# A change to a kernel

A Trainium2 kernel in raw Bass. Each change is traced through the code before it is run; then its result is given, and at the end why.

## The inputs

From the reference program:

~~~python
kernel_name = 'mk_conv_preact_d1_conv_nhwc768_8fdda3'
_drawn_inputs = setup_inputs
def setup_inputs(seed: int = 0):
    np.random.seed(seed)
    _w = jnp.asarray
    def _rec_inputs():
        import jax
        import jax.numpy as jnp
        _gk = jax.random.key(seed)
        x = 7.572e-06 + 1 * jax.random.normal(jax.random.fold_in(_gk, 1), (64, 14, 14, 768), jnp.float32)
        return x
    x = _rec_inputs()
    def _L0_conv_setup():
        import jax, jax.numpy as jnp
        import numpy as np
        B, H, W = (64, 14, 14)
        DIM, NH, LORA = (768, 12, 4)
        HD = DIM // NH
        key = jax.random.key(seed)
        ks = jax.random.split(key, 12)
        s = 0.02
        return {'x': jax.random.normal(ks[0], (B, H, W, DIM), dtype=jnp.float32), 'qkv_w': jax.random.normal(ks[1], (3 * DIM, DIM), dtype=jnp.float32) * s, 'qkv_b': jax.random.normal(ks[2], (3 * DIM,), dtype=jnp.float32) * s, 'proj_w': jax.random.normal(ks[3], (DIM, DIM), dtype=jnp.float32) * s, 'proj_b': jax.random.normal(ks[4], (DIM,), dtype=jnp.float32) * s, 'la_q': jax.random.normal(ks[5], (LORA, DIM), dtype=jnp.float32) * s, 'lb_q': jax.random.normal(ks[6], (DIM, LORA), dtype=jnp.float32) * s, 'la_v': jax.random.normal(ks[7], (LORA, DIM), dtype=jnp.float32) * s, 'lb_v': jax.random.normal(ks[8], (DIM, LORA), dtype=jnp.float32) * s, 'rel_pos_h': jax.random.normal(ks[9], (2 * H - 1, HD), dtype=jnp.float32) * s, 'rel_pos_w': jax.random.normal(ks[10], (2 * W - 1, HD), dtype=jnp.float32) * s}
    _L0_conv_all = _L0_conv_setup()
    _L0_conv_in = {k: v for k, v in _L0_conv_all.items() if k in ('qkv_w', 'qkv_b', 'proj_w', 'proj_b', 'la_q', 'lb_q', 'la_v', 'lb_v', 'rel_pos_h', 'rel_pos_w', )}
    del _L0_conv_all
    return {
        "x": x,
        "L0_conv_qkv_w": _L0_conv_in["qkv_w"],
        "L0_conv_qkv_b": _L0_conv_in["qkv_b"],
        "L0_conv_proj_w": _L0_conv_in["proj_w"],
        "L0_conv_proj_b": _L0_conv_in["proj_b"],
        "L0_conv_la_q": _L0_conv_in["la_q"],
        "L0_conv_lb_q": _L0_conv_in["lb_q"],
        "L0_conv_la_v": _L0_conv_in["la_v"],
        "L0_conv_lb_v": _L0_conv_in["lb_v"],
        "L0_conv_rel_pos_h": _L0_conv_in["rel_pos_h"],
        "L0_conv_rel_pos_w": _L0_conv_in["rel_pos_w"],
    }
def setup_inputs(seed=0):
    import zlib
    import numpy as np
    out = dict(_drawn_inputs(seed))
    spreads = {}
    factors = {'L0_conv_qkv_b': 5.121,
     'L0_conv_proj_b': 2.778,
     'L0_conv_la_q': 8.0,
     'L0_conv_lb_q': 8.0,
     'L0_conv_la_v': 8.0,
     'L0_conv_lb_v': 8.0,
     'L0_conv_rel_pos_h': 8.0,
     'L0_conv_rel_pos_w': 8.0}
    for name, (base, spread) in spreads.items():
        noise = np.random.default_rng([zlib.crc32(name.encode()), seed]).standard_normal(out[name].shape)
        drawn = base * np.exp(spread * noise) if base else spread * noise
        out[name] = jnp.asarray(drawn.astype(out[name].dtype))
    for name, factor in factors.items():
        out[name] = (out[name] * factor).astype(out[name].dtype)
    return out
~~~

## The kernel

This version passes the check below. Parts that the changes do not touch are left out, as marked.

~~~python
from contextlib import ExitStack
import concourse.bass as bass
from concourse import mybir
F32 = mybir.dt.float32
F16 = mybir.dt.float16
U32 = mybir.dt.uint32
ALU = mybir.AluOpType
ACT = mybir.ActivationFunctionType
AX = mybir.AxisListType
RMAX = bass.bass_isa.ReduceOp.max
B, H, W, C = 64, 14, 14, 768
NH, HD = 12, 64
LORA = 4
GROUPS = 32
EPS = 1e-5
PAIRS = B // 2
TOK = H * W
HALF = TOK // 2
NT = 2 * TOK
CT = C // 128
HP = NH // 2
GP = C // GROUPS // CT
SW = H * 2 * HP
RC = 3
RCH = (H + RC - 1) // RC
REL_ONE = 4096.0
REL_EXP = float(8.0 / REL_ONE)
SCALE = HD ** -0.5
PHASE1 = [("Q", 0, 0), ("S", 1, 5, 1), ("T", 1, 5, 0), ("N", 1, 5, 1), ("P", 1, 4, 1),
          ("Q", 0, 1), ("Q", 0, 2), ("P", 1, 5, 0), ("T", 1, 5, 1), ("Q", 0, 3), ("P", 1, 5, 1), ("Q", 0, 4),
          ("Q", 0, 5), ("Y", 1, 0), ("R", 0, 0), ("Y", 1, 1), ("Z", 1, 0), ("R", 0, 1),
          ("Y", 1, 2), ("Z", 1, 1), ("R", 0, 2), ("Y", 1, 3), ("Z", 1, 2), ("R", 0, 3), ("R", 0, 4),
          ("K", 0, 0), ("Z", 1, 3), ("Y", 1, 4), ("Y", 1, 5), ("Z", 1, 4),
          ("S", 0, 0, 0), ("N", 0, 0, 0), ("V", 0, 0), ("Z", 1, 5), ("VX", 0, 0)]
NEXT = {
    "pe": [("", "X0 X1", "", "X2"), ("", "X3 X4", "", "X5"), ("", "G0", "", "G1"), ("", "", "", ""), ("", "", "", "")],
    "act": [("", "X0 X1", "", "X2"), ("", "X3 X4", "", "X5"), ("", "", "", "G1"), ("", "H0", "", ""),
            ("H1", "H2", "", "")],
    "dve": [("", "", "X0 X1", "X2"), ("", "", "X3 X4", "X5 M0"), ("", "G0", "", "G1"), ("H0", "", "H1", ""),
# ... lines 40 to 43 left out
    for hp in range(1, HP):
# ... lines 45 to 54 left out
MIDDLE = PHASE1 + phase2("pe")
ACT_ORDER = PHASE1 + phase2("act")
DVE_ORDER = [PHASE1[1], PHASE1[0]] + PHASE1[2:] + phase2("dve")
RING_KINDS = ("Q", "K", "V", "VX", "R", "Y", "Z", "X", "G")
RING_STEPS = [s for s in MIDDLE if s[0] in RING_KINDS]
PER_PAIR = {"Q": 6, "K": 6, "V": 6, "VX": 6, "R": RCH, "Y": 6, "Z": 6, "X": 6, "G": 2}
def ring_bank(step):
    n = RING_STEPS.index(step)
    return (n + (n >= RING_STEPS.index(("Q", 0, 2))) + (n >= RING_STEPS.index(("Q", 0, 4)))) % 3
def ring_before(order, before, n):
    bank = ring_bank(order[n])
    for s in reversed(order[:n]):
        if s[0] in RING_KINDS and ring_bank(s) == bank:
            return s, 0
    for s in reversed(before):
        if s[0] in RING_KINDS and ring_bank(s) == bank:
            return s, 1
    return None, 0
class Turn:
    def __init__(self, q, par, half):
        self.q, self.par, self.half = q, par, half
    def of(self, old):
        if old == 0:
            return self
        if self.par == 0:
            return Turn(self.q - old, 1, self.half - (1 if old == 1 else 0))
        return Turn(self.q - old, 0, self.half + (1 if old == -1 else 0))
def wait(eng, sem, per, q, k):
    if isinstance(q, int):
        if per * q + k > 0:
            eng.wait_ge(sem, per * q + k)
    else:
        eng.wait_ge(sem, q * per + k)
def walk(eng, steps, middle, loop_pairs):
    first = [s for s in middle if s[1] != 1]
    last = [s for s in middle if s[1] != -1]
    lead = [s for s in middle if s[1] == -1]
    tail = [s for s in middle if s[1] == 1]
    steps("lead", lead, [], Turn(-1, 1, -1))
    steps("first", first, lead, Turn(0, 0, 0))
    with eng.Fori(0, loop_pairs // 2) as it:
        steps("loop", middle, middle, Turn(it * 2 + 1, 1, it))
        steps("loop", middle, middle, Turn(it * 2 + 2, 0, it + 1))
    n = loop_pairs + 1
    steps("last", last, middle, Turn(n, n % 2, n // 2))
    steps("tail", tail, last, Turn(n + 1, (n + 1) % 2, (n + 1) // 2))
def build(nc, x, qkv_w, qkv_b, proj_w, proj_b, la_q, lb_q, la_v, lb_v, rel_h, rel_w, out, pairs=PAIRS):
    V, A, T, G = nc.vector, nc.scalar, nc.tensor, nc.gpsimd
    with ExitStack() as keep:
        def sb(stack, name, shape, dt):
            return stack.enter_context(nc.sbuf_tensor(name, shape, dt))
# ... lines 106 to 110 left out
        ident = sb(keep, "ident", [128, 128], F32)
# ... lines 112 to 121 left out
        x_in = [keep.enter_context(nc.semaphore(f"x_in{i}")) for i in range(2)]
# ... lines 123 to 126 left out
def prepare(nc, g):
    V, A, T, G, sb = g["V"], g["A"], g["T"], g["G"], g["sb"]
    w_hi, w_lo, rt_hi, rt_lo, onehot = g["w_hi"], g["w_lo"], g["rt_hi"], g["rt_lo"], g["onehot"]
    ident, gmean, bias, pw, inv = g["ident"], g["gmean"], g["bias"], g["pw"], g["inv"]
    NR = 2 * H - 1
    with ExitStack() as own:
# ... lines 133 to 145 left out
        ring = own.enter_context(nc.psum_tensor("prep_ring", [128, 4, 512], F32))
        lora_ps = own.enter_context(nc.psum_tensor("lora_ps", [128, 4, 512], F32))
        sem = lambda name: own.enter_context(nc.semaphore(name))
# ... lines 149 to 154 left out
        turned, hi_made, lo_made = sem("turned"), sem("hi_made"), sem("lo_made")
# ... lines 156 to 159 left out
        @block.sync
        def _(sp):
            sp.dma_start(la[:, 0, :], g["la_q"]).then_inc(lora_in, 16)
            sp.dma_start(la[:, 1, :], g["la_v"]).then_inc(lora_in, 16)
            sp.dma_start(lbT[:, 0, :], g["lb_q"].rearrange("c r -> r c"),
                         allow_slow_non_contiguous=True).then_inc(lora_in, 16)
            sp.dma_start(lbT[:, 1, :], g["lb_v"].rearrange("c r -> r c"),
                         allow_slow_non_contiguous=True).then_inc(lora_in, 16)
            for i, src in ((0, g["qkv_w"][0:C]), (1, g["qkv_w"][C:2 * C]), (3, g["proj_w"]),
                           (2, g["qkv_w"][2 * C:3 * C])):
                sp.dma_start(stage[:, CT * i:CT * i + CT, :],
                             src.rearrange("(j p) c -> p j c", p=128)).then_inc(w_in[i], 16)
            sp.dma_start(g["x_sb"][:, 0], g["x_rows"][0]).then_inc(g["x_in"][0], 16)
        @block.scalar
        def _(act):
            act.dma_start(bias[:, 0:18], g["qkv_b"].rearrange("(j p) -> p j", p=128),
                          allow_slow_non_contiguous=True).then_inc(small_in, 16)
            act.dma_start(bias[:, 18:24], g["proj_b"].rearrange("(j p) -> p j", p=128),
                          allow_slow_non_contiguous=True).then_inc(small_in, 16)
            for copy in range(2):
                act.dma_start(rel[:, 0, copy, :], g["rel_h"]).then_inc(small_in, 16)
                act.dma_start(rel[:, 1, copy, :], g["rel_w"]).then_inc(small_in, 16)
            act.wait_ge(scaled, 1)
            for n, (grp, t, j0) in enumerate(turns):
                act.wait_ge(turned, n + 1)
                A.activation(w_hi[:, t, 128 * j0:128 * j0 + 384], ring[:, n % 4, 0:384], ACT.Copy,
                             scale=inv[:, grp:grp + 1]).then_inc(hi_made, 1)
            act.wait_ge(rel_ps_done, 1)
            for ax in range(2):
                A.activation(rel16[:, 0, ax, :], lora_ps[:, ax, 0:TOK], ACT.Copy,
                             scale=inv[:, 4:5]).then_inc(rel_hi_made, 1)
        @block.gpsimd
        def _(pool):
            count = [0]
            def step(ins):
                count[0] += 1
                ins.then_inc(pool_step, 1)
                pool.wait_ge(pool_step, count[0])
            step(G.memset(ident[:, :], 0.0))
            step(G.affine_select(out=ident[:, :], in_=ident[:, :], compare_op=ALU.not_equal, fill=1.0, base=0,
                                 pattern=[[-1, 128]], channel_multiplier=1))
            step(G.memset(gmean[:, :], 1.0 / GP))
            view = gmean[:, :].rearrange("p (a b) -> p a b", b=GP)
            step(G.affine_select(out=view, in_=view, compare_op=ALU.is_ge, fill=0.0, base=0,
                                 pattern=[[-GP, 128 // GP], [0, GP]], channel_multiplier=1))
            step(G.affine_select(out=view, in_=view, compare_op=ALU.is_ge, fill=0.0, base=GP - 1,
                                 pattern=[[GP, 128 // GP], [0, GP]], channel_multiplier=-1))
            step(G.memset(pick[:, :, :], 0.0))
            step(G.affine_select(out=pick[:, :, :], in_=pick[:, :, :], compare_op=ALU.not_equal, fill=1.0,
                                 base=1 - H, pattern=[[-1, H], [1, H]], channel_multiplier=1))
            step(G.memset(onehot[:, :], 0.0))
            for quad in range(4):
                view = onehot[:, :].rearrange("p (h w) -> p h w", h=H)
                pattern = [[-1, H], [0, W]] if quad % 2 == 0 else [[0, H], [-1, W]]
                for part in range(2):
                    step(G.affine_select(out=view, in_=view, compare_op=ALU.not_equal, fill=REL_ONE,
                                         base=-(32 * quad + 16 * part), pattern=pattern, channel_multiplier=1))
            step(G.memset(mask[:, :], 0.0))
            for at in range(16, 128, 16):
                step(G.affine_select(out=mask[:, :], in_=mask[:, :], compare_op=ALU.is_ge,
                                     fill=float(at // 16 % 2), base=at - 1, pattern=[[0, 1]],
                                     channel_multiplier=-1))
            G.memset(mx[:, :], 0.0).then_inc(consts_made, 1)
            pool.wait_ge(maxima, 1)
            G.partition_all_reduce(top[:, :], mx[:, :], 128, RMAX).then_inc(reduced, 1)
        @block.vector
        def _(dve):
            count = [0]
            def step(ins):
                count[0] += 1
                ins.then_inc(dve_step, 1)
                dve.wait_ge(dve_step, count[0])
# ... lines 232 to 235 left out
            def maximum(i):
                V.tensor_reduce(mx[:, i:i + 1], stage[:, CT * i:CT * i + CT, :], AX.XY, ALU.max,
                                apply_absolute_value=True)
# ... lines 239 to 259 left out
            step(V.tensor_tensor(mx[:, 0:3], mx[:, 0:3], bmx[:, 0:3], ALU.max))
            V.tensor_scalar(mx[:, :], mx[:, :], 1e-30, None, ALU.max).then_inc(maxima, 1)
            dve.wait_ge(reduced, 1)
            step(V.tensor_tensor(pw[:, :].bitcast(U32), top[:, :].bitcast(U32), expo[:, :], ALU.bitwise_and))
# ... lines 264 to 275 left out
            for n, (grp, t, j0) in enumerate(turns):
                dve.wait_ge(hi_made, n + 1)
                V.scalar_tensor_tensor(w_lo[:, t, 128 * j0:128 * j0 + 384], ring[:, n % 4, 0:384],
                                       inv[:, grp:grp + 1], w_hi[:, t, 128 * j0:128 * j0 + 384],
                                       ALU.mult, ALU.subtract).then_inc(lo_made, 1)
            for ax in range(2):
                dve.wait_ge(rel_hi_made, ax + 1)
                V.scalar_tensor_tensor(rel16[:, 1, ax, :], lora_ps[:, ax, 0:TOK], inv[:, 4:5],
                                       rel16[:, 0, ax, :], ALU.mult, ALU.subtract).then_inc(rel_lo_made, 1)
            dve.wait_ge(rel_lo_made, 2)
            for part, table in enumerate((rt_hi, rt_lo)):
# ... lines 287 to 291 left out
        @block.tensor
        def _(pe):
            pe.wait_ge(lora_in, 16 * 4)
            for n, j in enumerate(lora_tiles):
                if n >= 2:
                    pe.wait_ge(merged, n - 1)
                which, jj = n // CT, n % CT
                for half in range(2):
                    last = T.matmul(lora_ps[:, 2 * (n % 2) + half, 0:384],
                                    lbT[:, which, 128 * jj:128 * jj + 128],
                                    la[:, which, 384 * half:384 * half + 384], start=True, stop=True)
                last.then_inc(lora_done, 1)
            pe.wait_ge(merged, 12)
            pe.wait_ge(small_in, 16 * 6)
            pe.wait_ge(pool_step, 7)
            for ax in range(2):
                last = T.matmul(lora_ps[:, ax, 0:TOK], rel[:, ax, :, :].rearrange("r c d -> r (c d)"),
                                pick[:, :, :].rearrange("r a b -> r (a b)"), start=True, stop=True)
            last.then_inc(rel_ps_done, 1)
            pe.wait_ge(w_in[1], 16)
            pe.wait_ge(w_in[3], 16)
            for n, (grp, t, j0) in enumerate(turns):
                if n >= 4:
                    pe.wait_ge(lo_made, n - 3)
                for i in range(3):
                    if grp < 3:
                        src = stage[:, j0 + i, :].rearrange("p (a b) -> p b a", b=CT)[:, t, :]
                    else:
                        src = stage[:, j0 + i, 128 * t:128 * t + 128]
                    last = T.transpose(ring[:, n % 4, 128 * i:128 * i + 128], src, ident[:, :])
                last.then_inc(turned, 1)
def attend(nc, g, pairs):
    V, A, T, G, sb = g["V"], g["A"], g["T"], g["G"], g["sb"]
    w_hi, w_lo, rt_hi, rt_lo = g["w_hi"], g["w_lo"], g["rt_hi"], g["rt_lo"]
    onehot = g["onehot"]
    ident, gmean, bias = g["ident"], g["gmean"], g["bias"]
# ... lines 328 to 331 left out
    with ExitStack() as own:
        S = lambda name, shape, dt: sb(own, name, shape, dt)
        sem = lambda name: own.enter_context(nc.semaphore(name))
# ... lines 335 to 337 left out
        q_hi = S("q_hi", [128, HP, NT], F16)
        q_lo = S("q_lo", [128, HP, NT], F16)
        qw_hi = S("qw_hi", [128, HP, W, 2 * H], F16)
        qw_lo = S("qw_lo", [128, HP, W, 2 * H], F16)
        k_hi = S("k_hi", [128, 2, NT], F16)
        k_lo = S("k_lo", [128, 2, NT], F16)
        rel_sb = S("rel_sb", [128, HP, NT], F16)
        rel_q = S("rel_q", [128, HP, NT], F16)
        rel_part = S("rel_part", [128, 2, RC * SW], F16)
        vT = S("vT", [128, 2, NT], F32)
        v_hi = S("v_hi", [HALF, 2, 4, 128], F16)
        v_lo = S("v_lo", [HALF, 2, 4, 128], F16)
        prob = S("prob", [HALF, 2, 2, 2, TOK], F32)
        pT_hi = S("pT_hi", [HALF, 2, 2, 2 * TOK], F16)
        pT_lo = S("pT_lo", [HALF, 2, 2, 2 * TOK], F16)
        o_hi = S("o_hi", [128, HP, NT], F16)
        o_lo = S("o_lo", [128, HP, NT], F16)
        yT = S("yT", [128, 2, NT], F32)
        y_sb = S("y_sb", [HALF, 2, 4, 128], F32)
        row_max = S("row_max", [HALF, 2, 4], F32)
        neg_max = S("neg_max", [HALF, 2, 4], F32)
        row_sum = S("row_sum", [HALF, 2, 4], F32)
        row_inv = S("row_inv", [HALF, 2, 4], F32)
        stats = S("stats", [128, 2, CT, 6], F32)
        mean_var = S("mean_var", [128, 2, 2], F32)
        mean = S("mean", [128, 2], F32)
        spread = S("spread", [128, 2], F32)
        var_eps = S("var_eps", [128, 2], F32)
        rstd = S("rstd", [128, 2], F32)
        minus_half = S("minus_half", [128, 2], F32)
        ring = own.enter_context(nc.psum_tensor("ring", [128, 3, 512], F32))
        score = own.enter_context(nc.psum_tensor("score", [128, 2, 512], F32))
        pT = own.enter_context(nc.psum_tensor("pT", [128, 2, 512], F32))
        o_ps = own.enter_context(nc.psum_tensor("o_ps", [128, 512], F32))
        y_out = [sem("y_out0"), sem("y_out1")]
        rel_copied = sem("rel_copied")
        y_sb_free = sem("y_sb_free")
        done = {k: sem(f"done_{k}") for k in RING_KINDS}
        read = {k: sem(f"read_{k}") for k in RING_KINDS}
        hi_made = {k: sem(f"hi_made_{k}") for k in ("Q", "K", "VX", "R")}
        scores_done, neg_max_made, exps_done, probs_ready = (
            sem("scores_done"), sem("neg_max_made"), sem("exps_done"), sem("probs_ready"))
        pT_done, pT_hi_made, pT_lo_made = sem("pT_done"), sem("pT_hi_made"), sem("pT_lo_made")
        pv_done, o_hi_made, o_lo_made = sem("pv_done"), sem("o_hi_made"), sem("o_lo_made")
        row_max_made, row_inv_made = sem("row_max_made"), sem("row_inv_made")
        minus_half_made = sem("minus_half_made")
        stats_made, dev_made, rstd_made = sem("stats_made"), sem("dev_made"), sem("rstd_made")
        group_in, normed, xn_hi_made, xn_lo_made = sem("group_in"), sem("normed"), sem("xn_hi_made"), sem("xn_lo_made")
        block = own.enter_context(nc.Block())
        @block.sync
        def _(sp):
            def load(turn):
                q = turn.q
                if not (isinstance(q, int) and q < 2):
                    wait(sp, read["Z"], 6, q - 2, 6)
                sp.dma_start(x_sb[:, turn.par], x_rows[q]).then_inc(x_in[turn.par], 16)
            def store(turn, m):
                wait(sp, read["Z"], 6, turn.q, m + 1)
                sp.dma_start(out_rows[turn.q][:, :, 128 * m:128 * m + 128],
                             y_sb[:, m % 2]).then_inc(y_out[m % 2], 16)
            def copy_rel(turn):
                wait(sp, read["R"], RCH, turn.q, RCH)
                for head in range(2):
                    for ax in range(2):
                        at = 64 * head + 32 * ax
                        sp.dma_start(rel_q[at:at + 32],
                                     rel_sb[64 * ax + 32 * head:64 * ax + 32 * head + 32]).then_inc(rel_copied, 16)
            def steps(phase, order, before, turn):
                if phase not in ("lead", "first"):
                    for m in range(3):
                        store(turn.of(1), m)
                if phase not in ("lead", "tail"):
                    copy_rel(turn)
                if phase not in ("lead", "first"):
                    for m in range(3, 6):
                        store(turn.of(1), m)
                if phase not in ("lead", "last", "tail"):
                    load(turn.of(-1))
                if phase not in ("lead", "tail"):
                    if phase != "first":
                        for slot in range(2):
                            wait(sp, y_out[slot], 48, turn.q, 0)
                    sp.sem_inc(y_sb_free, 1)
            walk(sp, steps, MIDDLE, pairs - 2)
            for slot in range(2):
                sp.wait_ge(y_out[slot], 16 * 3 * pairs)
        @block.tensor
        def _(pe):
            def steps(phase, order, before, turn):
                for n, step in enumerate(order):
                    kind, old, k = step[:3]
                    t = turn.of(old)
                    if kind in RING_KINDS:
                        bank = ring_bank(step)
                        s, ago = ring_before(order, before, n)
                        if s is not None:
                            wait(pe, read[s[0]], PER_PAIR[s[0]], turn.q - ago - s[1], s[2] + 1)
                    if kind in ("Q", "K", "V"):
                        j = CT * "QKV".index(kind) + k
                        for c in range(CT):
                            if kind == "Q" and k == 0 and c % 2 == 0:
                                wait(pe, xn_lo_made, 3, t.q, c // 2 + 1)
                            for part, (w, xx) in enumerate(((w_hi, xn_hi), (w_hi, xn_lo), (w_lo, xn_hi))):
                                last = T.matmul(ring[:, bank, 0:NT], w[:, c, 128 * j:128 * j + 128],
# ... lines 442 to 444 left out
                    elif kind == "VX":
                        wait(pe, read["V"], 6, t.q, k + 1)
                        for i in range(4):
                            last = T.transpose(ring[0:HALF, bank, 128 * i:128 * i + 128],
                                               vT[:, k % 2, HALF * i:HALF * i + HALF], ident[:, :])
                        last.then_inc(done[kind], 1)
                    elif kind == "R":
                        if k == 0:
                            wait(pe, read["Q"], 6, t.q, 6)
                        T.matmul(ring[:, bank, 0:2], w_hi[:, 0, 0:128], w_hi[:, 0, 0:2], start=True, stop=True)
                        for i, row in enumerate(range(RC * k, min(RC * k + RC, H))):
# ... lines 456 to 467 left out
                    elif kind == "S":
                        unit = 2 * k + step[3]
                        if unit == 0:
                            wait(pe, rel_copied, 64, t.q, 64)
                        wait(pe, read["K"], 6, t.q, k + 1)
                        wait(pe, exps_done, 12, t.q, unit)
                        c0 = TOK * step[3]
                        keys = slice(c0, c0 + TOK)
                        for half in range(2):
                            qs = slice(c0 + HALF * half, c0 + HALF * half + HALF)
                            to = slice(TOK * half, TOK * half + TOK)
                            for part, (qq, kk) in enumerate(((q_hi, k_hi[:, k % 2, keys]), (q_lo, k_hi[:, k % 2, keys]),
                                                             (q_hi, k_lo[:, k % 2, keys]), (rel_q, onehot))):
                                for head in range(2):
                                    rows = slice(64 * head, 64 * head + 64)
                                    last = T.matmul(score[0:HALF, head, to], qq[rows, k, qs], kk[rows, :],
                                                    start=(part == 0), stop=(part == 3))
                        last.then_inc(scores_done, 1)
                    elif kind == "T":
                        unit = 2 * k + step[3]
                        wait(pe, probs_ready, 12, t.q, unit + 1)
                        wait(pe, pT_lo_made, 12, t.q, unit)
                        for head in range(2):
                            for kh in range(2):
                                for half in range(2):
                                    at = TOK * kh + HALF * half
                                    last = T.transpose(pT[0:HALF, head, at:at + HALF],
                                                       prob[:, step[3], head, half, HALF * kh:HALF * kh + HALF],
                                                       ident[0:HALF, 0:HALF])
                        last.then_inc(pT_done, 1)
                    elif kind == "P":
                        unit = 2 * k + step[3]
                        wait(pe, pT_lo_made, 12, t.q, unit + 1)
                        wait(pe, read["VX"], 6, t.q, k + 1)
                        if step[3] == 0:
                            wait(pe, o_lo_made, 6, t.q, k)
                        c0 = TOK * step[3]
                        for kh in range(2):
                            for part, (vv, pp) in enumerate(((v_hi, pT_hi), (v_hi, pT_lo), (v_lo, pT_hi))):
                                for head in range(2):
                                    rows = slice(64 * head, 64 * head + 64)
                                    last = T.matmul(o_ps[rows, c0:c0 + TOK], vv[:, k % 2, 2 * step[3] + kh, rows],
                                                    pp[:, step[3], head, TOK * kh:TOK * kh + TOK],
                                                    start=(kh == 0 and part == 0), stop=(kh == 1 and part == 2))
                        last.then_inc(pv_done, 1)
                    elif kind == "Y":
                        if k == 0:
                            wait(pe, o_lo_made, 6, t.q, 6)
                        j = 3 * CT + k
                        for c in range(HP):
                            for part, (w, oo) in enumerate(((w_hi, o_hi), (w_hi, o_lo), (w_lo, o_hi))):
                                last = T.matmul(ring[:, bank, 0:NT], w[:, c, 128 * j:128 * j + 128], oo[:, c, :],
                                                start=(c == 0 and part == 0), stop=(c == HP - 1 and part == 2))
                        last.then_inc(done[kind], 1)
                    elif kind == "Z":
                        wait(pe, read["Y"], 6, t.q, k + 1)
                        for i in range(4):
                            last = T.transpose(ring[0:HALF, bank, 128 * i:128 * i + 128],
                                               yT[:, k % 2, HALF * i:HALF * i + HALF], ident[:, :])
                        last.then_inc(done[kind], 1)
                    elif kind == "X":
                        if k == 0:
                            wait(pe, x_in[t.par], 16, t.half, 16)
                        for i in range(4):
                            src = x_sb[:, t.par, i, :].rearrange("p (a b) -> p b a", b=CT)[:, k, :]
                            last = T.transpose(ring[:, bank, HALF * i:HALF * i + HALF], src, ident[0:HALF, 0:HALF])
                        last.then_inc(done[kind], 1)
                    elif kind == "G":
                        wait(pe, group_in, 2, t.q, k + 1)
                        src = mean_var[:, :, 0] if k == 0 else spread[:, :]
                        T.matmul(ring[:, bank, 0:2], gmean[:, :], src, start=True, stop=True).then_inc(done[kind], 1)
            walk(pe, steps, MIDDLE, pairs - 2)
        @block.scalar
        def _(act):
            def steps(phase, order, before, turn):
                for step in order:
# ... lines 544 to 546 left out
                    if kind in ("Q", "K"):
                        wait(act, done[kind], 6, t.q, k + 1)
                        j = CT * "QK".index(kind) + k
                        to = q_hi[:, k, :] if kind == "Q" else k_hi[:, k % 2, :]
# ... lines 551 to 555 left out
                    elif kind == "V":
                        wait(act, done[kind], 6, t.q, k + 1)
                        A.activation(vT[:, k % 2, :], ring[:, bank, 0:NT], ACT.Copy).then_inc(read["V"], 1)
                    elif kind == "VX":
                        wait(act, done[kind], 6, t.q, k + 1)
                        if not (phase == "first" and k < 2):
                            wait(act, pv_done, 12, t.q, 2 * k - 2)
                        A.activation(v_hi[:, k % 2].rearrange("p a b -> p (a b)"), ring[0:HALF, bank, :],
                                     ACT.Copy).then_inc(hi_made[kind], 1)
                    elif kind == "R":
                        wait(act, done[kind], RCH, t.q, k + 1)
                        wait(act, read["R"], RCH, t.q, max(k - 1, 0))
                        n = SW * min(RC, H - RC * k)
                        A.activation(rel_part[:, k % 2, 0:n], ring[:, bank, 0:n], ACT.Copy,
                                     scale=rel_hi_scale[:, :]).then_inc(hi_made[kind], 1)
                    elif kind == "N":
                        unit = 2 * k + step[3]
                        wait(act, neg_max_made, 12, t.q, unit + 1)
                        for i in range(4):
                            head, half = i // 2, i % 2
                            last = A.activation(prob[:, step[3], head, half, :],
                                                score[0:HALF, head, TOK * half:TOK * half + TOK], ACT.Exp,
                                                bias=neg_max[:, step[3], i:i + 1], scale=exp_scale[0:HALF, :],
                                                accum_out=row_sum[:, step[3], i:i + 1])
                        last.then_inc(exps_done, 1)
                    elif kind == "T":
                        unit = 2 * k + step[3]
                        wait(act, pT_done, 12, t.q, unit + 1)
                        if not (phase == "first" and unit < 2):
                            wait(act, pv_done, 12, t.q, unit - 1)
                        A.activation(pT_hi[:, step[3]], pT[0:HALF, :, 0:2 * TOK], ACT.Copy).then_inc(pT_hi_made, 1)
                    elif kind == "P" and step[3] == 1:
                        wait(act, pv_done, 12, t.q, 2 * k + 2)
                        A.activation(o_hi[:, k, :], o_ps[:, 0:NT], ACT.Identity,
                                     bias=bias[:, 2 * CT + k:2 * CT + k + 1]).then_inc(o_hi_made, 1)
                    elif kind == "Y":
                        wait(act, done[kind], 6, t.q, k + 1)
                        if k >= 2:
                            wait(act, done["Z"], 6, t.q, k - 1)
                        A.activation(yT[:, k % 2, :], ring[:, bank, 0:NT], ACT.Identity,
                                     bias=bias[:, 3 * CT + k:3 * CT + k + 1],
                                     scale=y_scale[:, :]).then_inc(read["Y"], 1)
                    elif kind == "X":
                        wait(act, done[kind], 6, t.q, k + 1)
                        if k == 0:
                            wait(act, xn_lo_made, 3, t.q, 0)
                        A.activation(xT[:, k, :], ring[:, bank, 0:NT], ACT.Copy).then_inc(read["X"], 1)
                    elif kind == "H":
                        wait(act, normed, 3, t.q, k + 1)
                        two = slice(2 * k, 2 * k + 2)
                        A.activation(xn_hi[:, t.par, two], xT[:, two, :], ACT.Copy).then_inc(xn_hi_made, 1)
            walk(act, steps, ACT_ORDER, pairs - 2)
        @block.gpsimd
        def _(pool):
            def steps(phase, order, before, turn):
                for step in order:
                    if step[0] == "G" and step[2] == 1:
                        t = turn.of(step[1])
                        wait(pool, read["G"], 2, t.q, 2)
                        G.tensor_tensor(rstd[:, :], var_eps[:, :], minus_half[:, :], ALU.pow).then_inc(rstd_made, 1)
                    elif step[0] == "H":
                        t = turn.of(step[1])
                        wait(pool, xn_hi_made, 3, t.q, step[2] + 1)
                        two = slice(2 * step[2], 2 * step[2] + 2)
                        G.tensor_tensor(xn_lo[:, t.par, two], xT[:, two, :], xn_hi[:, t.par, two],
                                        ALU.subtract).then_inc(xn_lo_made, 1)
            G.memset(minus_half[:, :], -0.5).then_inc(minus_half_made, 1)
            pool.wait_ge(minus_half_made, 1)
            walk(pool, steps, ACT_ORDER, pairs - 2)
        @block.vector
        def _(dve):
            def steps(phase, order, before, turn):
                for n, step in enumerate(order):
                    kind, old, k = step[:3]
                    t = turn.of(old)
                    bank = ring_bank(step) if kind in RING_KINDS else 0
# ... lines 632 to 642 left out
                    elif kind == "VX":
                        wait(dve, hi_made[kind], 6, t.q, k + 1)
                        V.tensor_tensor(v_lo[:, k % 2].rearrange("p a b -> p (a b)"), ring[0:HALF, bank, :],
                                        v_hi[:, k % 2].rearrange("p a b -> p (a b)"),
                                        ALU.subtract).then_inc(read[kind], 1)
                    elif kind == "R":
                        wait(dve, hi_made[kind], RCH, t.q, k + 1)
# ... lines 650 to 663 left out
                    elif kind == "S":
                        unit = 2 * k + step[3]
                        wait(dve, scores_done, 12, t.q, unit + 1)
                        V.tensor_reduce(row_max[:, step[3], :],
                                        score[0:HALF, :, 0:2 * TOK].rearrange("p a (b k) -> p a b k", b=2),
                                        AX.X, ALU.max).then_inc(row_max_made, 1)
                        wait(dve, row_max_made, 12, t.q, unit + 1)
                        V.tensor_scalar(neg_max[:, step[3], :], row_max[:, step[3], :], neg_scale[0:HALF, :], None,
                                        ALU.mult).then_inc(neg_max_made, 1)
                    elif kind == "N":
                        unit = 2 * k + step[3]
                        wait(dve, exps_done, 12, t.q, unit + 1)
                        V.reciprocal(row_inv[:, step[3], :], row_sum[:, step[3], :]).then_inc(row_inv_made, 1)
                        wait(dve, row_inv_made, 12, t.q, unit + 1)
                        for i in range(4):
                            pr = prob[:, step[3], i // 2, i % 2, :]
                            last = V.tensor_scalar(pr, pr, row_inv[:, step[3], i:i + 1], None, ALU.mult)
                        last.then_inc(probs_ready, 1)
                    elif kind == "T":
                        unit = 2 * k + step[3]
                        wait(dve, pT_hi_made, 12, t.q, unit + 1)
                        V.tensor_tensor(pT_lo[:, step[3]], pT[0:HALF, :, 0:2 * TOK], pT_hi[:, step[3]],
                                        ALU.subtract).then_inc(pT_lo_made, 1)
                    elif kind == "P" and step[3] == 1:
                        wait(dve, o_hi_made, 6, t.q, k + 1)
                        V.scalar_tensor_tensor(o_lo[:, k, :], o_ps[:, 0:NT], bias[:, 2 * CT + k:2 * CT + k + 1],
                                               o_hi[:, k, :], ALU.add, ALU.subtract).then_inc(o_lo_made, 1)
                    elif kind == "Z":
                        wait(dve, done[kind], 6, t.q, k + 1)
                        if k >= 2:
                            wait(dve, y_out[k % 2], 48, t.q, 16 * (k // 2))
                        else:
# ... lines 696 to 698 left out
                    elif kind == "X":
                        wait(dve, read["X"], 6, t.q, k + 1)
                        for image in range(2):
                            V.bn_stats(stats[:, image, k, :],
                                       xT[:, k, TOK * image:TOK * image + TOK]).then_inc(stats_made, 1)
                    elif kind == "M":
                        wait(dve, stats_made, 12, t.q, 12)
# ... lines 706 to 708 left out
                    elif kind == "G" and k == 0:
                        wait(dve, done["G"], 2, t.q, 1)
                        V.tensor_copy(mean[:, :], ring[:, bank, 0:2]).then_inc(read["G"], 1)
                        wait(dve, read["G"], 2, t.q, 1)
                        V.tensor_tensor(spread[:, :], mean_var[:, :, 0], mean[:, :], ALU.subtract).then_inc(dev_made, 1)
                        wait(dve, dev_made, 2, t.q, 1)
                        V.tensor_tensor(spread[:, :], spread[:, :], spread[:, :], ALU.mult).then_inc(dev_made, 1)
                        wait(dve, dev_made, 2, t.q, 2)
                        V.tensor_tensor(spread[:, :], spread[:, :], mean_var[:, :, 1], ALU.add).then_inc(group_in, 1)
                    elif kind == "G":
                        wait(dve, done["G"], 2, t.q, 2)
                        V.tensor_scalar(var_eps[:, :], ring[:, bank, 0:2], EPS, None, ALU.add).then_inc(read["G"], 1)
                    elif kind == "H":
                        if k == 0:
                            wait(dve, rstd_made, 1, t.q, 1)
                        for image in range(2):
                            part = xT[:, 2 * k:2 * k + 2, TOK * image:TOK * image + TOK]
                            last = V.tensor_scalar(part, part, mean[:, image:image + 1], rstd[:, image:image + 1],
                                                   ALU.subtract, ALU.mult)
                        last.then_inc(normed, 1)
            walk(dve, steps, DVE_ORDER, pairs - 2)
_INS = ["x", "L0_conv_qkv_w", "L0_conv_qkv_b", "L0_conv_proj_w", "L0_conv_proj_b", "L0_conv_la_q",
        "L0_conv_lb_q", "L0_conv_la_v", "L0_conv_lb_v", "L0_conv_rel_pos_h", "L0_conv_rel_pos_w"]
def kernel(**inputs):
    import numpy as np
    import concourse.bacc as bacc
    from concourse.bass_utils import run_bass_kernel_spmd
    nc = bacc.Bacc("TRN2", target_bir_lowering=False, num_devices=1)
    arrays, args = {}, []
    for name in _INS:
        a = np.ascontiguousarray(inputs[name])
        arrays[f"in_{name}"] = a
        args.append(nc.dram_tensor(f"in_{name}", a.shape, mybir.dt.from_np(a.dtype), kind="ExternalInput").ap())
    args.append(nc.dram_tensor("out_0", (B, H, W, C), F32, kind="ExternalOutput").ap())
# ... lines 743 to 746 left out
~~~

## The check

Each version is built for the chip and then run in the instruction-level simulator with its race detector on. The run must end, and the outputs must be finite and agree with the reference within bounds. A version can fail by a data race, a semaphore race, a deadlock, NaN or inf, wrong values, a read of memory that it has not written, or a refusal by the build. The simulator fills memory that was never written with NaN and refuses most reads of bytes that still belong to an earlier tile.

## Change 1, to the kernel above

~~~diff
--- before.py
+++ after.py
@@ -16,6 +16,8 @@
 PAIRS = B // 2
 TOK = H * W
 HALF = TOK // 2
+ROWS = 112
+KEYS = 128
 NT = 2 * TOK
 CT = C // 128
 HP = NH // 2
@@ -27,7 +29,7 @@
 REL_EXP = float(8.0 / REL_ONE)
 SCALE = HD ** -0.5
 PHASE1 = [("Q", 0, 0), ("S", 1, 5, 1), ("T", 1, 5, 0), ("N", 1, 5, 1), ("P", 1, 4, 1),
-          ("Q", 0, 1), ("Q", 0, 2), ("P", 1, 5, 0), ("T", 1, 5, 1), ("Q", 0, 3), ("P", 1, 5, 1), ("Q", 0, 4),
+          ("Q", 0, 1), ("Q", 0, 2), ("P", 1, 5, 0), ("T", 1, 5, 1), ("Q", 0, 3), ("Q", 0, 4), ("P", 1, 5, 1),
           ("Q", 0, 5), ("Y", 1, 0), ("R", 0, 0), ("Y", 1, 1), ("Z", 1, 0), ("R", 0, 1),
           ("Y", 1, 2), ("Z", 1, 1), ("R", 0, 2), ("Y", 1, 3), ("Z", 1, 2), ("R", 0, 3), ("R", 0, 4),
           ("K", 0, 0), ("Z", 1, 3), ("Y", 1, 4), ("Y", 1, 5), ("Z", 1, 4),
@@ -344,15 +346,15 @@
         rel_sb = S("rel_sb", [128, HP, NT], F16)
         rel_q = S("rel_q", [128, HP, NT], F16)
         rel_part = S("rel_part", [128, 2, RC * SW], F16)
-        vT = S("vT", [128, 2, NT], F32)
+        vT = S("vT_yT", [128, 2, NT], F32)
+        yT = vT
         v_hi = S("v_hi", [HALF, 2, 4, 128], F16)
         v_lo = S("v_lo", [HALF, 2, 4, 128], F16)
         prob = S("prob", [HALF, 2, 2, 2, TOK], F32)
-        pT_hi = S("pT_hi", [HALF, 2, 2, 2 * TOK], F16)
-        pT_lo = S("pT_lo", [HALF, 2, 2, 2 * TOK], F16)
+        split = S("split", [ROWS, 2, 2, 2, 2, 2, KEYS], F16)
+        turned = S("turned", [128, 2, 2, 2, 2, 2, ROWS], F16)
         o_hi = S("o_hi", [128, HP, NT], F16)
         o_lo = S("o_lo", [128, HP, NT], F16)
-        yT = S("yT", [128, 2, NT], F32)
         y_sb = S("y_sb", [HALF, 2, 4, 128], F32)
         row_max = S("row_max", [HALF, 2, 4], F32)
         neg_max = S("neg_max", [HALF, 2, 4], F32)
@@ -367,7 +369,6 @@
         minus_half = S("minus_half", [128, 2], F32)
         ring = own.enter_context(nc.psum_tensor("ring", [128, 3, 512], F32))
         score = own.enter_context(nc.psum_tensor("score", [128, 2, 512], F32))
-        pT = own.enter_context(nc.psum_tensor("pT", [128, 2, 512], F32))
         o_ps = own.enter_context(nc.psum_tensor("o_ps", [128, 512], F32))
         y_out = [sem("y_out0"), sem("y_out1")]
         rel_copied = sem("rel_copied")
@@ -375,9 +376,9 @@
         done = {k: sem(f"done_{k}") for k in RING_KINDS}
         read = {k: sem(f"read_{k}") for k in RING_KINDS}
         hi_made = {k: sem(f"hi_made_{k}") for k in ("Q", "K", "VX", "R")}
-        scores_done, neg_max_made, exps_done, probs_ready = (
-            sem("scores_done"), sem("neg_max_made"), sem("exps_done"), sem("probs_ready"))
-        pT_done, pT_hi_made, pT_lo_made = sem("pT_done"), sem("pT_hi_made"), sem("pT_lo_made")
+        scores_done, neg_max_made, exps_done = sem("scores_done"), sem("neg_max_made"), sem("exps_done")
+        head0_hi_made, head1_hi_made, split_made = sem("head0_hi_made"), sem("head1_hi_made"), sem("split_made")
+        split_zeroed, sp_go, turned_in = sem("split_zeroed"), sem("sp_go"), sem("turned_in")
         pv_done, o_hi_made, o_lo_made = sem("pv_done"), sem("o_hi_made"), sem("o_lo_made")
         row_max_made, row_inv_made = sem("row_max_made"), sem("row_inv_made")
         minus_half_made = sem("minus_half_made")
@@ -402,7 +403,15 @@
                         at = 64 * head + 32 * ax
                         sp.dma_start(rel_q[at:at + 32],
                                      rel_sb[64 * ax + 32 * head:64 * ax + 32 * head + 32]).then_inc(rel_copied, 16)
+            def turn_probs(turn, hp, image):
+                wait(sp, split_made, 12, turn.q, 2 * hp + image + 1)
+                sp.sem_inc(sp_go, 1)
+                sp.dma_start_transpose(turned[:, image].rearrange("p a b c d r -> p (a b c d) r"),
+                                       split[:, image].rearrange("r a b c d k -> r (a b c d k)")).then_inc(turned_in, 16)
             def steps(phase, order, before, turn):
+                if phase not in ("lead", "first"):
+                    for image in range(2):
+                        turn_probs(turn.of(1), HP - 1, image)
                 if phase not in ("lead", "first"):
                     for m in range(3):
                         store(turn.of(1), m)
@@ -418,6 +427,9 @@
                         for slot in range(2):
                             wait(sp, y_out[slot], 48, turn.q, 0)
                     sp.sem_inc(y_sb_free, 1)
+                    for hp in range(HP - 1):
+                        for image in range(2):
+                            turn_probs(turn, hp, image)
             walk(sp, steps, MIDDLE, pairs - 2)
             for slot in range(2):
                 sp.wait_ge(y_out[slot], 16 * 3 * pairs)
@@ -483,31 +495,19 @@
                                     last = T.matmul(score[0:HALF, head, to], qq[rows, k, qs], kk[rows, :],
                                                     start=(part == 0), stop=(part == 3))
                         last.then_inc(scores_done, 1)
-                    elif kind == "T":
-                        unit = 2 * k + step[3]
-                        wait(pe, probs_ready, 12, t.q, unit + 1)
-                        wait(pe, pT_lo_made, 12, t.q, unit)
-                        for head in range(2):
-                            for kh in range(2):
-                                for half in range(2):
-                                    at = TOK * kh + HALF * half
-                                    last = T.transpose(pT[0:HALF, head, at:at + HALF],
-                                                       prob[:, step[3], head, half, HALF * kh:HALF * kh + HALF],
-                                                       ident[0:HALF, 0:HALF])
-                        last.then_inc(pT_done, 1)
                     elif kind == "P":
                         unit = 2 * k + step[3]
-                        wait(pe, pT_lo_made, 12, t.q, unit + 1)
+                        wait(pe, turned_in, 192, t.q, 16 * unit + 16)
                         wait(pe, read["VX"], 6, t.q, k + 1)
                         if step[3] == 0:
                             wait(pe, o_lo_made, 6, t.q, k)
                         c0 = TOK * step[3]
                         for kh in range(2):
-                            for part, (vv, pp) in enumerate(((v_hi, pT_hi), (v_hi, pT_lo), (v_lo, pT_hi))):
+                            for part, (vv, pp) in enumerate(((v_hi, 0), (v_hi, 1), (v_lo, 0))):
                                 for head in range(2):
                                     rows = slice(64 * head, 64 * head + 64)
                                     last = T.matmul(o_ps[rows, c0:c0 + TOK], vv[:, k % 2, 2 * step[3] + kh, rows],
-                                                    pp[:, step[3], head, TOK * kh:TOK * kh + TOK],
+                                                    turned[0:HALF, step[3], pp, head, :, kh, 0:HALF],
                                                     start=(kh == 0 and part == 0), stop=(kh == 1 and part == 2))
                         last.then_inc(pv_done, 1)
                     elif kind == "Y":
@@ -580,10 +580,14 @@
                         last.then_inc(exps_done, 1)
                     elif kind == "T":
                         unit = 2 * k + step[3]
-                        wait(act, pT_done, 12, t.q, unit + 1)
+                        wait(act, row_inv_made, 12, t.q, unit + 1)
                         if not (phase == "first" and unit < 2):
                             wait(act, pv_done, 12, t.q, unit - 1)
-                        A.activation(pT_hi[:, step[3]], pT[0:HALF, :, 0:2 * TOK], ACT.Copy).then_inc(pT_hi_made, 1)
+                        for half in range(2):
+                            last = A.activation(split[0:HALF, step[3], 0, 0, half, :, 0:HALF],
+                                                prob[:, step[3], 0, half, :].rearrange("p (a k) -> p a k", a=2),
+                                                ACT.Copy, scale=row_inv[:, step[3], half:half + 1])
+                        last.then_inc(head0_hi_made, 1)
                     elif kind == "P" and step[3] == 1:
                         wait(act, pv_done, 12, t.q, 2 * k + 2)
                         A.activation(o_hi[:, k, :], o_ps[:, 0:NT], ACT.Identity,
@@ -604,6 +608,7 @@
                         wait(act, normed, 3, t.q, k + 1)
                         two = slice(2 * k, 2 * k + 2)
                         A.activation(xn_hi[:, t.par, two], xT[:, two, :], ACT.Copy).then_inc(xn_hi_made, 1)
+            act.wait_ge(split_zeroed, 1)
             walk(act, steps, ACT_ORDER, pairs - 2)
         @block.gpsimd
         def _(pool):
@@ -619,6 +624,7 @@
                         two = slice(2 * step[2], 2 * step[2] + 2)
                         G.tensor_tensor(xn_lo[:, t.par, two], xT[:, two, :], xn_hi[:, t.par, two],
                                         ALU.subtract).then_inc(xn_lo_made, 1)
+            G.memset(split[:, :, :, :, :, :, :].rearrange("r s a b c d k -> r (s a b c d k)"), 0.0).then_inc(split_zeroed, 1)
             G.memset(minus_half[:, :], -0.5).then_inc(minus_half_made, 1)
             pool.wait_ge(minus_half_made, 1)
             walk(pool, steps, ACT_ORDER, pairs - 2)
@@ -675,15 +681,22 @@
                         wait(dve, exps_done, 12, t.q, unit + 1)
                         V.reciprocal(row_inv[:, step[3], :], row_sum[:, step[3], :]).then_inc(row_inv_made, 1)
                         wait(dve, row_inv_made, 12, t.q, unit + 1)
-                        for i in range(4):
-                            pr = prob[:, step[3], i // 2, i % 2, :]
-                            last = V.tensor_scalar(pr, pr, row_inv[:, step[3], i:i + 1], None, ALU.mult)
-                        last.then_inc(probs_ready, 1)
+                        for half in range(2):
+                            last = V.tensor_scalar(split[0:HALF, step[3], 0, 1, half, :, 0:HALF],
+                                                   prob[:, step[3], 1, half, :].rearrange("p (a k) -> p a k", a=2),
+                                                   row_inv[:, step[3], 2 + half:3 + half], None, ALU.mult)
+                        last.then_inc(head1_hi_made, 1)
                     elif kind == "T":
                         unit = 2 * k + step[3]
-                        wait(dve, pT_hi_made, 12, t.q, unit + 1)
-                        V.tensor_tensor(pT_lo[:, step[3]], pT[0:HALF, :, 0:2 * TOK], pT_hi[:, step[3]],
-                                        ALU.subtract).then_inc(pT_lo_made, 1)
+                        for head in (1, 0):
+                            wait(dve, head1_hi_made if head else head0_hi_made, 12, t.q, unit + 1)
+                            for half in range(2):
+                                last = V.scalar_tensor_tensor(
+                                    split[0:HALF, step[3], 1, head, half, :, 0:HALF],
+                                    prob[:, step[3], head, half, :].rearrange("p (a k) -> p a k", a=2),
+                                    row_inv[:, step[3], 2 * head + half:2 * head + half + 1],
+                                    split[0:HALF, step[3], 0, head, half, :, 0:HALF], ALU.mult, ALU.subtract)
+                        last.then_inc(split_made, 1)
                     elif kind == "P" and step[3] == 1:
                         wait(dve, o_hi_made, 6, t.q, k + 1)
                         V.scalar_tensor_tensor(o_lo[:, k, :], o_ps[:, 0:NT], bias[:, 2 * CT + k:2 * CT + k + 1],
@@ -726,6 +739,7 @@
                             last = V.tensor_scalar(part, part, mean[:, image:image + 1], rstd[:, image:image + 1],
                                                    ALU.subtract, ALU.mult)
                         last.then_inc(normed, 1)
+            dve.wait_ge(split_zeroed, 1)
             walk(dve, steps, DVE_ORDER, pairs - 2)
 _INS = ["x", "L0_conv_qkv_w", "L0_conv_qkv_b", "L0_conv_proj_w", "L0_conv_proj_b", "L0_conv_la_q",
         "L0_conv_lb_q", "L0_conv_la_v", "L0_conv_lb_v", "L0_conv_rel_pos_h", "L0_conv_rel_pos_w"]
~~~

### Trace

1. The diff, hunk by hunk.
- Constants `ROWS = 112`, `KEYS = 128`.
- `PHASE1`: `("P", 1, 5, 1)` moves behind `("Q", 0, 4)`.
- Buffers: `yT = vT`. `pT_hi` and `pT_lo` give way to `split` [112, 2,2,2,2,2, 128] and `turned` [128, 2,2,2,2,2, 112], both F16.
- PSUM `pT` goes.
- Semaphores: `probs_ready` and the `pT_*` trio go. `head0_hi_made`, `head1_hi_made`, `split_made`, `split_zeroed`, `sp_go` and `turned_in` come.
- SP: `turn_probs` issues one DMA transpose per unit.
- PE: step T goes; P waits `turned_in` and reads `turned`.
- ScalarE T writes the head 0 high part into `split`.
- GpSimd zeroes `split`.
- VectorE N writes the head 1 high part into `split`; VectorE T writes both low parts.
- ScalarE and VectorE wait `split_zeroed` before their walks.

2. Ring order. P is not in `RING_KINDS`, so moving it leaves `RING_STEPS` and `ring_bank` unchanged. Y(1,0) still follows P(1,5,1), and it waits `o_lo_made` 6. The move closes.

3. Does `yT = vT` let V overwrite a slot that Z still reads? V(0,0) writes slot 0 after `done["V"]` 1. On PE, Z(1,4), the slot 0 reader, comes before V(0,0), and the Trainium skill's TensorE page says matmuls complete in program order. Z(1,5) reads slot 1, and V(0,1) comes after it on PE. In the other direction, Y(1,0) writes slot 0 after `done["Y"]` 1. Every VX of that pair precedes this on PE, because each P waits `read["VX"]`. The alias closes.

4. Shapes. `split[:, image]` flattens to [112, 16*128 = 2048] and `turned[:, image]` to [128, 16*112 = 1792]; both hold 229376 elements. The dtype is 2-byte, 112 is a multiple of 16, the issuer is SP and the destination is SBUF. Block (a,b,c,d) of 128 columns becomes 128 partitions by 112 columns. P reads `turned[0:HALF, step[3], pp, head, :, kh, 0:HALF]`, which is [98 keys, 2 halves, 98 queries], 196 columns into `o_ps`. That fits the index order if the builder accepts the blockwise form; the Trainium skill does not say how the call arranges blocks.

5. Unwritten bytes. Rows 98..111 and keys 98..127 of `split` are written only by the memset. `split_zeroed` is waited by ScalarE and VectorE, and SP starts after `split_made`, which VectorE posts. Those bytes are zero before any transpose. Per partition, `split` takes 8192 B and `turned` 7168 B, against 6272 B and 3136 B removed: growth of 5952 B, with the total not formable from the printed lines.

6. Normalisation. N no longer scales `prob` in place. The copy with `scale=row_inv`, the head 1 `tensor_scalar` and the low-part `ALU.mult, ALU.subtract` apply the inverse once each. The values are consistent. ScalarE T waits `row_inv_made` unit+1, so it sees the reciprocal.

7. `prob` reuse. ScalarE N(u) rewrites `prob[image]` after `neg_max_made` u+1. In VectorE's printed order, S(5,1) stands ahead of T(5,0), and the pair order is S(u), T(u-1), N(u). So T(u-2), the last VectorE reader, sits before S(u) on that engine. phase2 is left out, so this rests on the visible PHASE1 end. No fault is shown.

8. `turned` reuse. DMA u writes `turned[image]`, last read by P(u-2). ScalarE T(u) waits `pv_done` at unit-1, which is P(u-2) finished. VectorE T(u) waits `head0_hi_made`, and SP waits `split_made`. The write is ordered.

9. `split` reuse by the T steps. DMA u-2 reads all of `split[:, image]`. ScalarE T(u) waits for P(u-2), and P(u-2) waited `turned_in` 16*(u-2)+16. VectorE's low-part write for head 1 in T(u) comes first in its loop and waits only `head1_hi_made`, not ScalarE's T(u). Before T(10), though, VectorE passes S(11), which PE reaches after P(8) and its `turned_in` wait, so that write does not depend on N(u).

10. `split` reuse by N. VectorE N(u) writes `split[0:HALF, step[3], 0, 1, half, :, 0:HALF]`. Its waits are `exps_done` u+1 and `row_inv_made` u+1. Take u = 11, wholly inside printed `PHASE1`: S(5,1), T(5,0), N(5,1), P(4,1). The earlier reader of image 1 is DMA 9 (hp 4, image 1).
- VectorE before N(11): T(10) waits `head0_hi_made` 11. ScalarE T(10) waited `pv_done` 9, so units 0..8 are finished. P(8) waited `turned_in` 144, DMAs 0..8.
- `exps_done` 12 comes from ScalarE N(11), behind `neg_max_made` 12, behind `scores_done` 12 from PE S(11). PE reaches S(11) before P(9).
- DMA 9's completion is waited first by P(9), `turned_in` 160, which stands after N(11) in every order.

11. Can another line close it? `turned_in` is a new semaphore, waited only in the PE P branch, so no left-out old line can wait on it. SP's own program order gives issue only, not completion. `sp_go` is never waited. The removed in-place scaling wrote `prob`, which no DMA read, so the old waits never covered this. VectorE's write of head 1 of image 1 is therefore unordered with the transpose of unit 9 reading it. The same applies to image 0, where the next pair's units repeat it through phase2.

12. `turned_in` count. DMA 10 may be issued once `split_made` is 11, and that needs only P(8). DMAs 9 and 10 can then be in flight on one semaphore, and P(9)'s wait for 160 can be filled partly by DMA 10's engines. The Trainium skill's DMA page warns of exactly this: one semaphore per in-flight slot, since completion is not FIFO. This is a second fault, a semaphore race, if the check does not treat the queue as ordered.

13. Deadlock check. SP waits in order: units 0..9 after `y_sb_free`, then units 10 and 11 at the head of the next phase, before stores. T(11) needs `pv_done` 10, from P(9), which needs DMA 9 already issued. No cycle appears.

14. Weighing. N's early write of `split` head 1 against the in-flight transpose from two units before has no ordering on any schedule. The shared `turned_in` depends on how completions of one queue are counted. The forecast is a data race on `split`, with the semaphore race as the near alternative.

Verdict before the run: it fails with a data race (chance of passing: 8 in 100).

### Result

The version failed with a semaphore race.

~~~text
SemaphoreRace: SP (I-733) increments semaphore 156:turned_in from 16 to 32 and is not ordered after PE (I-1595)'s wait for it >= 16, which can be met by SP (I-730) (incremented it to 16) and also by this update: on hardware the wait may pass after either.
~~~

## Trying a fix

Step 12 found it: SP I-730 takes `turned_in` to 16, I-733 to 32, and PE I-1595 waits for 16. Each image needs its own count. Step 10's early `split` write in VectorE N also needs a wait, on that image's previous transpose.

~~~diff
--- before.py
+++ after.py
@@ -379,5 +379,6 @@
         scores_done, neg_max_made, exps_done = sem("scores_done"), sem("neg_max_made"), sem("exps_done")
         head0_hi_made, head1_hi_made, split_made = sem("head0_hi_made"), sem("head1_hi_made"), sem("split_made")
-        split_zeroed, sp_go, turned_in = sem("split_zeroed"), sem("sp_go"), sem("turned_in")
+        split_zeroed, sp_go = sem("split_zeroed"), sem("sp_go")
+        turned_in = [sem("turned_in0"), sem("turned_in1")]
         pv_done, o_hi_made, o_lo_made = sem("pv_done"), sem("o_hi_made"), sem("o_lo_made")
         row_max_made, row_inv_made = sem("row_max_made"), sem("row_inv_made")
@@ -408,5 +409,5 @@
                 sp.sem_inc(sp_go, 1)
                 sp.dma_start_transpose(turned[:, image].rearrange("p a b c d r -> p (a b c d) r"),
-                                       split[:, image].rearrange("r a b c d k -> r (a b c d k)")).then_inc(turned_in, 16)
+                                       split[:, image].rearrange("r a b c d k -> r (a b c d k)")).then_inc(turned_in[image], 16)
             def steps(phase, order, before, turn):
                 if phase not in ("lead", "first"):
@@ -498,5 +499,5 @@
                     elif kind == "P":
                         unit = 2 * k + step[3]
-                        wait(pe, turned_in, 192, t.q, 16 * unit + 16)
+                        wait(pe, turned_in[step[3]], 96, t.q, 16 * k + 16)
                         wait(pe, read["VX"], 6, t.q, k + 1)
                         if step[3] == 0:
@@ -682,4 +683,5 @@
                         V.reciprocal(row_inv[:, step[3], :], row_sum[:, step[3], :]).then_inc(row_inv_made, 1)
                         wait(dve, row_inv_made, 12, t.q, unit + 1)
+                        wait(dve, turned_in[step[3]], 96, t.q, 16 * k)
                         for half in range(2):
                             last = V.tensor_scalar(split[0:HALF, step[3], 0, 1, half, :, 0:HALF],
~~~

Each image posts 16 six times a pair, hence 96. Transpose u follows `split_made`, ScalarE's `pv_done` wait and P(u-2), which counted transpose u-2, so no two share a count in flight. VectorE N(u) waits for transpose u-2, whose T step likely stands earlier in every order, so no cycle is expected. One more semaphore is taken. The left-out phase2 order and the blockwise layout of the transpose remain the risks. Chance of passing: 82 in 100.

The patched version passed the check.

The run confirms that the patched version passes. The patched version was not run on a chip. The split count cures the reported fault. The VectorE wait gives up the overlap of N's head 1 write with the transpose two units back, which was the unordered access, and no run tested that hunk alone. That each T step stands early enough in `phase2` was a guess at left-out lines, marked "likely".

## Why change 1 failed

The message reports a breach of this rule: an update that the wait did not count, and that could meet it in place of a counted one, must be ordered after the wait, or after the increments that it counted. The Trainium skill's DMA page states the same hazard for two in-flight DMAs on one semaphore, whose engines finish independently. P could then read stale `turned`, so a chip could be harmed too (not run).

Before the change P waited `pT_lo_made`, which VectorE posted in its own program order, so each later increment came after the counted ones.

The trace in hindsight. Step 12 found the cause; step 14 went wrong by ranking it second as "the near alternative". Step 12 left it conditional: "if the check does not treat the queue as ordered". Yet step 11 had already said that SP order "gives issue only, not completion", and the DMA page gives completion as not FIFO. Those settle the condition.

Step 12 also tried units 9 and 10, not the first trip. At unit 1 of phase "first", `if not (phase == "first" and unit < 2)` skips the `pv_done` wait, whose target `unit - 1` would be 0 in any case. No printed wait holds the second transpose behind the first P, so the collision is already there. The order of these units is in left-out lines of `phase2`; the message, with its counts 16 and 32, bears the collision out. The `split` overwrite of steps 10 and 11 needs unit 2 at the earliest, since it sets N(u) against transpose u-2. Taking the first trip would have put the semaphore race ahead of the data race.

That second hazard stands in the printed order, though no run reported it. The patched version removes it with `wait(dve, turned_in[step[3]], 96, t.q, 16 * k)` before N writes `split`.

To carry over. When a change makes several DMAs increment one semaphore and a wait counts some of them but not all, test for each pair of a counted transfer and a later one that the wait did not count, beginning with the first two, whether the later can be issued before that wait has passed and with no other wait for the earlier one's full completion in front of it; issue order on one queue does not order their completions. Rank such a collision against other faults by the first trip on which each can occur.
